# A change to a kernel

A Trainium2 kernel in Tile for eight cores. Each change is traced through the code before it is run; then its result is given, and at the end why.

## The inputs

From the reference program:

~~~python
kernel_name = 'mk_vit_tower_d2_tok_img512_r4_68f498'
~~~

The reference program's inputs, by name, type and shape, before any split over the cores:

~~~text
x: bfloat16 [64, 3, 64, 64]
L0_tok_W: bfloat16 [128, 768]
L0_tok_b: bfloat16 [128]
L0_attn_W_in: bfloat16 [512, 128]
L0_attn_b_in: bfloat16 [512]
L0_attn_W_out: bfloat16 [128, 256]
L0_attn_b_out: bfloat16 [128]
L0_ffn_Wg: bfloat16 [128, 8]
L0_ffn_W1: bfloat16 [8, 128, 128]
L0_ffn_b1: bfloat16 [8, 128]
L0_ffn_W2: bfloat16 [8, 128, 128]
L0_ffn_b2: bfloat16 [8, 128]
L0_ffn_gamma: bfloat16 [8, 128]
L0_ffn_beta: bfloat16 [8, 128]
L1_attn_Wq: bfloat16 [8, 128, 128]
L1_attn_bq: bfloat16 [8, 128]
L1_attn_Wk: bfloat16 [8, 128, 128]
L1_attn_bk: bfloat16 [8, 128]
L1_attn_Wv: bfloat16 [8, 128, 128]
L1_attn_bv: bfloat16 [8, 128]
L1_attn_Wo: bfloat16 [1024, 128]
L1_ffn_gate_w: bfloat16 [8, 128]
L1_ffn_biases: bfloat16 [8]
L1_ffn_w1: bfloat16 [8, 128, 256]
L1_ffn_w3: bfloat16 [8, 128, 256]
L1_ffn_w2: bfloat16 [8, 256, 128]
L1_ffn_sw1: bfloat16 [128, 256]
L1_ffn_sw3: bfloat16 [128, 256]
L1_ffn_sw2: bfloat16 [256, 128]
~~~

## The kernel

This version passes the check below.

~~~python
import math
import concourse.bass as bass
import concourse.tile as tile
from concourse import mybir
BF = mybir.dt.bfloat16
F32 = mybir.dt.float32
ALU = mybir.AluOpType
ACT = mybir.ActivationFunctionType
AX = mybir.AxisListType
PS = bass.MemoryType.PSUM
CORES = ("core_a", "core_b", "hbm")
def input_shard_spec():
    return {
        "x": (CORES, None, None, None),
        "L1_attn_Wq": (CORES, None, None),
        "L1_attn_bq": (CORES, None),
        "L1_attn_Wk": (CORES, None, None),
        "L1_attn_bk": (CORES, None),
        "L1_attn_Wv": (CORES, None, None),
        "L1_attn_bv": (CORES, None),
        "L1_attn_Wo": (CORES, None),
    }
def kernel(tc, ins, outs):
    nc = tc.nc
    ins = {k: v[tuple(slice(None) for _ in v.shape)] for k, v in ins.items()}
    outs = [v[tuple(slice(None) for _ in v.shape)] for v in outs]
    class InOrder:
        def __init__(self, eng):
            self.eng = eng
        def __getattr__(self, name):
            f = getattr(self.eng, name)
            def call(*a, **k):
                r = f(*a, **k)
                return tc.keep_in_program_order(r) if hasattr(r, "ins") else r
            return call
    PE, DVE, SC, GP = InOrder(nc.tensor), InOrder(nc.vector), InOrder(nc.scalar), InOrder(nc.gpsimd)
    from contextlib import ExitStack
    with ExitStack() as es:
        wp = es.enter_context(tc.tile_pool(name="wp", bufs=1))
        sp = es.enter_context(tc.tile_pool(name="sp", bufs=2))
        pres = es.enter_context(tc.tile_pool(name="pres", bufs=1, space=PS))
        ptp = es.enter_context(tc.tile_pool(name="ptp", bufs=2, space=PS))
        pa = es.enter_context(tc.tile_pool(name="pa", bufs=4, space=PS))
        def W(shape, dt, name):
            return wp.tile(shape, dt, name=name)
        MM = lambda out, lhsT, rhs, start=False, stop=False: PE.matmul(
            out, lhsT, rhs, start=start, stop=stop, skip_group_check=True)
        x96 = W([96, 1024], BF, "x96")
        xs = ins["x"].rearrange("b c (i p) w -> (b c i) (p w)", p=16)
        for hh, q in ((0, nc.sync), (1, nc.scalar)):
            q.dma_start(x96[:, hh * 512:(hh + 1) * 512], xs[:, hh * 512:(hh + 1) * 512])
        SC.preload_act_table_set("natural_log_exp_and_others")
        tokW = W([128, 768], BF, "tokW")
        nc.sync.dma_start(tokW[:], ins["L0_tok_W"])
        Win = W([128, 4, 128], BF, "Win")
        nc.sync.dma_start(Win[:], ins["L0_attn_W_in"].rearrange("(c p) d -> p c d", p=128))
        tokb = W([1, 128], BF, "tokb")
        nc.sync.dma_start(tokb[:], ins["L0_tok_b"].unsqueeze(0))
        bin_ = W([1, 512], BF, "bin_")
        nc.sync.dma_start(bin_[:], ins["L0_attn_b_in"].unsqueeze(0))
        Wout = W([128, 256], BF, "Wout")
        nc.sync.dma_start(Wout[:], ins["L0_attn_W_out"])
        bout = W([1, 128], BF, "bout")
        nc.sync.dma_start(bout[:], ins["L0_attn_b_out"].unsqueeze(0))
        qkv = {}
        for n in ("Wq", "Wk", "Wv"):
            t = W([128, 128], BF, n)
            nc.sync.dma_start(t[:], ins["L1_attn_" + n][0])
            qkv[n] = t
        Wo = W([128, 128], BF, "Wo")
        nc.sync.dma_start(Wo[:], ins["L1_attn_Wo"])
        Wg = W([128, 8], BF, "Wg")
        nc.sync.dma_start(Wg[:], ins["L0_ffn_Wg"])
        W1 = W([128, 8, 128], BF, "W1")
        nc.sync.dma_start(W1[:], ins["L0_ffn_W1"].rearrange("e d h -> d e h"))
        W2 = W([128, 8, 128], BF, "W2")
        nc.sync.dma_start(W2[:], ins["L0_ffn_W2"].rearrange("e h d -> h e d"))
        w1 = W([128, 9, 256], BF, "w1")
        nc.sync.dma_start(w1[:, 8, :], ins["L1_ffn_sw1"])
        nc.sync.dma_start(w1[:, 0:8, :], ins["L1_ffn_w1"].rearrange("e d h -> d e h"))
        w3 = W([128, 9, 256], BF, "w3")
        nc.sync.dma_start(w3[:, 8, :], ins["L1_ffn_sw3"])
        nc.sync.dma_start(w3[:, 0:8, :], ins["L1_ffn_w3"].rearrange("e d h -> d e h"))
        w2 = W([128, 9, 2, 128], BF, "w2")
        nc.sync.dma_start(w2[:, 8], ins["L1_ffn_sw2"].rearrange("(h c) d -> h c d", c=2))
        nc.sync.dma_start(w2[:, 0:8], ins["L1_ffn_w2"].rearrange("e (h c) d -> h e c d", c=2))
        def ident(t):
            GP.memset(t[:], 0.0)
            GP.affine_select(out=t[:], in_=t[:], compare_op=ALU.not_equal, fill=1.0, base=0,
                             pattern=[[-1, 128]], channel_multiplier=1)
        idb = W([128, 128], BF, "idb")
        ident(idb)
        idf = W([128, 128], F32, "idf")
        ident(idf)
        zt = W([128, 512], BF, "zt")
        DVE.memset(zt[:], 0.0)
        junk = pres.tile([128, 512], F32, name="junk")
        def warm(n, w=512):
            for _ in range(n):
                MM(junk[:, 0:w], zt[:, 0:128], zt[:, 0:w], start=True, stop=True)
        warm(4)
        warm(1, 320)
        ones = W([1, 256], BF, "ones")
        DVE.memset(ones[:], 1.0)
        nq = W([128, 1], F32, "nq")
        DVE.memset(nq[:], -0.25)
        bqv = W([1, 256], BF, "bqv")
        GP.dma_start(bqv[:, 0:128], ins["L1_attn_bq"])
        GP.dma_start(bqv[:, 128:256], ins["L1_attn_bv"])
        oh = W([8, 8, 128], BF, "oh")
        GP.memset(oh[:], 0.0)
        GP.affine_select(out=oh[:], in_=oh[:], compare_op=ALU.not_equal, fill=1.0, base=0,
                         pattern=[[-1, 8], [0, 128]], channel_multiplier=1)
        b1 = W([8, 128], BF, "b1")
        GP.dma_start(b1[:], ins["L0_ffn_b1"])
        b2 = W([1, 8, 128], BF, "b2")
        GP.dma_start(b2[:], ins["L0_ffn_b2"].unsqueeze(0))
        gam = W([8, 128], BF, "gam")
        GP.dma_start(gam[:], ins["L0_ffn_gamma"])
        bet = W([8, 128], BF, "bet")
        GP.dma_start(bet[:], ins["L0_ffn_beta"])
        gw = W([8, 128], BF, "gw")
        GP.dma_start(gw[:], ins["L1_ffn_gate_w"])
        gbias = W([1, 8], BF, "gbias")
        GP.dma_start(gbias[:], ins["L1_ffn_biases"].unsqueeze(0))
        def transp(srcs, pool=ptp, tag="tp"):
            pt = pool.tile([128, len(srcs), 128], BF, name="pt", tag=tag)
            for i, s in enumerate(srcs):
                PE.transpose(pt[:, i, 0:s.shape[0]], s, idb[0:s.shape[0], 0:s.shape[0]])
            return pt
        xr = W([96, 2, 4, 8, 16], BF, "xr")
        xT = W([128, 2, 3, 128], BF, "xT")
        WT = W([128, 6, 128], BF, "WT")
        xv = x96[:].rearrange("p (h y j z) -> p h j y z", h=2, y=8, j=4)
        res = pres.tile([128, 128], F32, name="res")
        px = []
        for hh in range(2):
            DVE.tensor_copy(xr[:, hh], xv[:, hh])
            px.append(pa.tile([128, 4, 96], BF, name="px", tag="a"))
            for j in range(4):
                PE.transpose(px[hh][:, j, :], xr[:, hh, j].rearrange("p y z -> p (y z)"), idb[0:96, 0:96])
        for hh in range(2):
            d = xT[:, hh].rearrange("p c (b i j) -> p c b i j", b=8, i=4)
            SC.copy(d, px[hh][:].rearrange("p j (b c i) -> p c b i j", b=8, c=3))
        pt = [transp([tokW[:, i * 128:(i + 1) * 128] for i in (3 * h, 3 * h + 1, 3 * h + 2)]) for h in range(2)]
        DVE.tensor_copy(WT[:, 0:3], pt[0][:])
        DVE.tensor_copy(WT[:, 3:6], pt[1][:])
        pwin = transp([Win[:, i, :] for i in range(4)], pa, "a")
        MM(res[:], ones[:, 0:128], tokb[:], start=True)
        for k in range(6):
            MM(res[:], xT[:, k % 2, k // 2, :], WT[:, k, :], stop=(k == 5))
        bin2 = W([1, 512], BF, "bin2")
        DVE.tensor_scalar(bin2[:, 0:256], bin_[:, 0:256], 2.0, None, ALU.mult)
        WinT = W([128, 4, 128], BF, "WinT")
        SC.mul(WinT[:, 0:2], pwin[:, 0:2], 2.0)
        SC.copy(WinT[:, 2:4], pwin[:, 2:4])
        pto = transp([Wout[:, i * 128:(i + 1) * 128] for i in range(2)], pa, "a")
        pqkv = transp([qkv["Wq"][:], qkv["Wk"][:], qkv["Wv"][:]])
        pb = pa.tile([128, 2, 2], BF, name="pb", tag="a")
        PE.transpose(pb[:, 0, 0:1], bqv[:, 0:128], idb[0:1, 0:1])
        PE.transpose(pb[:, 1, 0:1], bqv[:, 128:256], idb[0:1, 0:1])
        RT = 1e5 ** 0.5
        def rsqrt(out, var, bias=0.0):
            l = sp.tile([128, 1], F32, name="lnv")
            SC.activation(l[:], var, ACT.Ln, scale=1e5, bias=1.0)
            SC.activation(out, l[:], ACT.Exp, scale=-0.5, bias=bias)
        def diags(out, col):
            GP.affine_select(out=out[:], in_=col.unsqueeze(2).broadcast_to([128, 8, 128]), compare_op=ALU.is_equal,
                             fill=0.0, base=0, pattern=[[0, 8], [-1, 128]], channel_multiplier=1)
        def layernorm(n, src, want_lo=True):
            st = sp.tile([128, 6], F32, name="st" + n)
            DVE.bn_stats(st[:], src)
            mv = sp.tile([128, 2], F32, name="mv" + n)
            DVE.bn_aggr(mv[:], st[:])
            rs = sp.tile([128, 1], F32, name="rs" + n)
            rsqrt(rs[:], mv[:, 1:2])
            xc = sp.tile([128, 128], F32, name="xc" + n)
            DVE.tensor_scalar(xc[:], src, mv[:, 0:1], RT, ALU.subtract, ALU.mult)
            xh = sp.tile([128, 128], F32, name="xh" + n)
            DVE.tensor_scalar(xh[:], xc[:], rs[:], None, ALU.mult)
            pt = ptp.tile([128, 128], F32, name="ptx", tag="tp")
            PE.transpose(pt[:], xh[:], idf[:])
            hi = sp.tile([128, 128], BF, name="hi" + n)
            DVE.tensor_copy(hi[:], pt[:])
            lo = None
            if want_lo:
                lo = sp.tile([128, 128], BF, name="lo" + n)
                DVE.tensor_sub(lo[:], pt[:], hi[:])
            return hi, lo
        pg = pa.tile([128, 256], F32, name="pg", tag="a")
        ph = pa.tile([128, 256], F32, name="ph", tag="a")
        for c in (2, 3, 0, 1):
            o = (ph if c < 2 else pg)[:, (c % 2) * 128:(c % 2 + 1) * 128]
            MM(o, (bin2 if c < 2 else bin_)[:, c * 128:(c + 1) * 128], ones[:, 0:128], start=(c % 2 == 0))
        MM(ph[:], ones[:, 0:128], ones[:])
        warm(2)
        hi, lo = layernorm("1", res[:])
        SC.preload_act_table_set("exp_and_others")
        WoutT = W([128, 2, 128], F32, "WoutT")
        SC.mul(WoutT[:], pto[:], 0.25)
        for t in (hi, lo):
            for c in range(4):
                o = (ph if c < 2 else pg)[:, (c % 2) * 128:(c % 2 + 1) * 128]
                MM(o, WinT[:, c, :], t[:], stop=(t is lo))
        MM(res[:], ones[:, 0:128], bout[:])
        qkvT = W([128, 3, 128], BF, "qkvT")
        DVE.tensor_copy(qkvT[:], pqkv[:])
        bT = W([128, 2, 1], BF, "bT")
        DVE.tensor_copy(bT[:], pb[:, :, 0:1])
        pAM = pa.tile([128, 258], F32, name="pAM", tag="a")
        MM(pAM[:, 0:128], qkvT[:, 0, :], qkvT[:, 1, :], start=True)
        MM(pAM[:, 128:129], qkvT[:, 1, :], bT[:, 0, :], start=True)
        MM(pAM[:, 129:257], qkvT[:, 2, :], Wo[:], start=True)
        MM(pAM[:, 257:258], Wo[:], bT[:, 1, :], start=True, stop=True)
        th = sp.tile([128, 256], F32, name="th")
        SC.activation(th[:], ph[:], ACT.Tanh, scale=0.25, bias=nq[:])
        tg = sp.tile([128, 256], F32, name="tg")
        SC.activation(tg[:], pg[:], ACT.Tanh, scale=0.5)
        ga = sp.tile([128, 256], F32, name="ga")
        SC.activation(ga[:], tg[:], ACT.Copy, scale=-0.5, bias=0.5)
        GP.memset(ga[:, 0:256:16], 0.0)
        mineA = W([128, 258], BF, "mineA")
        SC.mul(mineA[:, 0:129], pAM[:, 0:129], 128.0 ** -0.5)
        SC.copy(mineA[:, 129:258], pAM[:, 129:258])
        SC.preload_act_table_set("natural_log_exp_and_others")
        pH = [pa.tile([128, 4, 128], F32, name="pH", tag="a") for _ in range(2)]
        u = sp.tile([128, 256], F32, name="u")
        gb = sp.tile([128, 256], F32, name="gb")
        H = [sp.tile([128, 128], F32, name="H%d" % c) for c in range(2)]
        sl = [slice(0, 128), slice(128, 256)]
        for c in range(2):
            DVE.scalar_tensor_tensor(u[:, sl[c]], th[:, sl[c]], 1.0, ph[:, sl[c]], ALU.add, ALU.max)
        for c in range(2):
            DVE.scalar_tensor_tensor(gb[:, sl[c]], tg[:, sl[c]], 1.0, u[:, sl[c]], ALU.add, ALU.mult)
        for i in range(2):
            MM(pH[i][:], b1[:], oh[:, 4 * i:4 * i + 4, :], start=True)
        warm(4)
        for c in range(2):
            DVE.tensor_tensor_scan(H[c][:], ga[:, sl[c]], gb[:, sl[c]], 0.0, ALU.mult, ALU.add)
            MM(res[:], H[c][:], WoutT[:, c, :], stop=(c == 1))
        bmask = W([128, 8, 16], BF, "bmask")
        GP.memset(bmask[:], 1.0)
        GP.affine_select(out=bmask[:], in_=bmask[:], compare_op=ALU.is_ge, fill=0.0, base=0,
                         pattern=[[-16, 8], [0, 16]], channel_multiplier=1)
        GP.affine_select(out=bmask[:], in_=bmask[:], compare_op=ALU.is_ge, fill=0.0, base=15,
                         pattern=[[16, 8], [0, 16]], channel_multiplier=-1)
        allA = W([128, 8, 258], BF, "allA")
        with tc.collective(replica_groups=[list(range(8))], shared_outs=[allA[:]], sems=1) as cc:
            (recv,) = cc.sems
            cc.remote_dma_broadcast_einops(allA[:], mineA[:], remote_sem=recv, repeat="R p f -> S p R f")
            cc.wait_inc(recv, 16, acquire=[allA[:]])
        pY = [pa.tile([128, 4, 128], F32, name="pY", tag="a") for _ in range(2)]
        for i in range(2):
            MM(pY[i][:], ones[:, 0:128], b2[:, 4 * i:4 * i + 4, :], start=True)
        warm(3)
        hi, lo = layernorm("2", res[:])
        pl = ptp.tile([128, 8], F32, name="pl", tag="tp")
        for e in range(8):
            MM(pH[e // 4][:, e % 4, :], W1[:, e, :], hi[:], stop=True)
            if e == 1:
                MM(pl[:], hi[:], Wg[:], start=True)
            if e == 3:
                MM(pl[:], lo[:], Wg[:], stop=True)
        hT = [W([128, 4, 128], BF, "hT%d" % i) for i in range(2)]
        for i in range(2):
            SC.activation(hT[i][:], pH[i][:], ACT.Relu)
        lg = sp.tile([128, 8], F32, name="lg")
        DVE.tensor_copy(lg[:], pl[:])
        mx = sp.tile([128, 8], F32, name="mx")
        DVE.max(mx[:], lg[:])
        o = [sp.tile([128, 8], BF, name="o%d" % k) for k in range(2)]
        for k in range(2):
            DVE.tensor_tensor(o[k][:], lg[:], mx[:, k:k + 1].broadcast_to([128, 8]), ALU.is_equal)
        o1f = sp.tile([128, 8], F32, name="o1f")
        DVE.tensor_tensor(o1f[:], lg[:], mx[:, 1:2].broadcast_to([128, 8]), ALU.is_equal)
        dm = sp.tile([128, 1], F32, name="dm")
        DVE.tensor_sub(dm[:], mx[:, 1:2], mx[:, 0:1])
        od = [W([128, 8, 128], BF, "od%d" % k) for k in range(2)]
        diags(od[0], o[0][:])
        def od1(e):
            DVE.tensor_scalar(od[1][:, e, :], idb[:], o1f[:, e:e + 1], None, ALU.mult)
        for e in range(4):
            od1(e)
        for e in range(8):
            MM(pY[e // 4][:, e % 4], hT[e // 4][:, e % 4], W2[:, e, :], stop=True)
        pn = ptp.tile([8, 2, 128], BF, name="pn", tag="tp")
        for k in range(2):
            PE.transpose(pn[:, k, :], o[k][:], idb[:])
        warm(3)
        ed = sp.tile([128, 1], F32, name="ed")
        SC.activation(ed[:], dm[:], ACT.Exp)
        ls = sp.tile([128, 1], F32, name="ls")
        SC.activation(ls[:], ed[:], ACT.Ln, bias=1.0)
        YE = [W([128, 4, 128], BF, "YE%d" % i) for i in range(2)]
        SC.copy(YE[0][:], pY[0][:])
        lng = sp.tile([128, 2], F32, name="lng")
        LR = 0.5 * math.log(1e5)
        DVE.tensor_scalar(lng[:, 0:1], ls[:], -1.0, LR, ALU.mult, ALU.add)
        DVE.tensor_scalar(lng[:, 1:2], dm[:], ls[:], LR, ALU.subtract, ALU.add)
        for e in range(4, 7):
            od1(e)
        g = sp.tile([128, 2], F32, name="g")
        SC.activation(g[:], lng[:], ACT.Exp)
        SC.copy(YE[1][:], pY[1][:])
        od1(7)
        oT = sp.tile([8, 2, 128], BF, name="oT")
        DVE.tensor_copy(oT[:], pn[:])
        c0 = sp.tile([128, 8], F32, name="c0")
        DVE.tensor_scalar(c0[:], o[0][:], g[:, 0:1], None, ALU.mult)
        oc = sp.tile([128, 8], BF, name="oc")
        DVE.scalar_tensor_tensor(oc[:], o[1][:], g[:, 1:2], c0[:], ALU.mult, ALU.add)
        py = [pa.tile([128, 128], F32, name="py", tag="a") for _ in range(2)]
        for e in range(8):
            MM(py[0][:], od[0][:, e, :], YE[e // 4][:, e % 4], start=(e == 0), stop=(e == 7))
        pGB = ptp.tile([128, 2, 128], F32, name="pGB", tag="tp")
        for k in range(2):
            MM(pGB[:, k, :], oT[:, k, :], gam[:], start=(k == 0), stop=(k == 1))
        GB = sp.tile([128, 2, 128], F32, name="GB")
        SC.copy(GB[:], pGB[:])
        pc = ptp.tile([8, 128], BF, name="pc", tag="tp")
        PE.transpose(pc[:], oc[:], idb[:])
        oTc = sp.tile([8, 128], BF, name="oTc")
        SC.mul(oTc[:], pc[:], 1.0 / RT)
        pgw = ptp.tile([128, 8], BF, name="pgw", tag="tp")
        PE.transpose(pgw[:], gw[:], idb[0:8, 0:8])
        gwT = W([128, 8], BF, "gwT")
        SC.copy(gwT[:], pgw[:])
        for e in range(8):
            MM(py[1][:], od[1][:, e, :], YE[e // 4][:, e % 4], start=(e == 0), stop=(e == 7))
            if e == 5:
                MM(res[:], oTc[:], bet[:])
        w = [sp.tile([128, 128], F32, name="w2k") for _ in range(2)]
        mv = [sp.tile([128, 2], F32, name="mv2k") for _ in range(2)]
        a2 = [sp.tile([128, 1], F32, name="a2k") for _ in range(2)]
        def slot_stats(k):
            st = sp.tile([128, 6], F32, name="st2k")
            DVE.bn_stats(st[:], py[k][:])
            DVE.bn_aggr(mv[k][:], st[:])
            rsqrt(a2[k][:], mv[k][:, 1:2], lng[:, k:k + 1])
        def slot_w(k):
            DVE.scalar_tensor_tensor(w[k][:], py[k][:], mv[k][:, 0:1], GB[:, k, :], ALU.subtract, ALU.mult)
        slot_stats(0)
        kbm = W([128, 8], BF, "kbm")
        DVE.tensor_copy(kbm[:], allA[:, :, 128])
        slot_w(0)
        mbs = sp.tile([128, 1], F32, name="mbs")
        DVE.reduce_sum(mbs[:], allA[:, :, 257], AX.X)
        mbd = sp.tile([128, 128], BF, name="mbd")
        DVE.tensor_copy(mbd[:], mbs[:].broadcast_to([128, 128]))
        slot_stats(1)
        slot_w(1)
        hA = sp.tile([128, 128], F32, name="hA")
        DVE.scalar_tensor_tensor(hA[:], w[0][:], a2[0][:], res[:], ALU.mult, ALU.add)
        h2 = sp.tile([128, 128], F32, name="h2")
        DVE.scalar_tensor_tensor(h2[:], w[1][:], a2[1][:], hA[:], ALU.mult, ALU.add)
        pk = ptp.tile([8, 128], BF, name="pk", tag="tp")
        PE.transpose(pk[:], kbm[:], idb[:])
        kbr = W([8, 128], BF, "kbr")
        SC.copy(kbr[:], pk[:])
        pG = [pa.tile([128, 2, 128], F32, name="pG", tag="a") for _ in range(4)]
        for i in range(4):
            MM(pG[i][:], kbr[:], oh[:, 2 * i:2 * i + 2, :], start=True)
        warm(3)
        MM(res[:], idf[:], h2[:], start=True)
        MM(res[:], mbd[:], idb[:])
        warm(3)
        hi, _ = layernorm("3", h2[:], want_lo=False)
        GT = W([128, 8, 8, 16], BF, "GT")
        for i in range(8):
            MM(pG[i // 2][:, i % 2, :], allA[:, i, 0:128], hi[:], stop=True)
        for i in range(4):
            d = GT[:, :, i * 2:(i + 1) * 2, :].rearrange("p b h q -> p h b q")
            (SC.copy if i % 2 == 0 else DVE.tensor_copy)(d, pG[i][:].rearrange("p h (b q) -> p h b q", b=8))
        Vm = W([128, 8, 128], BF, "Vm")
        pS = ptp.tile([128, 8, 16], F32, name="pS", tag="tp")
        for b in range(8):
            MM(pS[:, b, :], GT[:, b].rearrange("p h q -> p (h q)"), hi[:, b * 16:(b + 1) * 16], start=True, stop=True)
        pV = [pa.tile([128, 4, 128], F32, name="pV", tag="a") for _ in range(2)]
        for hf in range(2):
            MM(pV[hf][:], hi[:], allA[:, hf * 4:(hf + 1) * 4, 129:257], start=True, stop=True)
        warm(4)
        m8 = sp.tile([128, 8], F32, name="m8")
        DVE.reduce_max(m8[:], pS[:], AX.X)
        Sm = sp.tile([128, 8, 16], F32, name="Sm")
        DVE.tensor_sub(Sm[:], pS[:], m8[:].unsqueeze(2).broadcast_to([128, 8, 16]))
        Ex = sp.tile([128, 8, 16], F32, name="Ex")
        SC.activation(Ex[:], Sm[:], ACT.Exp)
        for hf in range(2):
            SC.copy(Vm[:, hf * 4:(hf + 1) * 4, :], pV[hf][:])
        s8 = sp.tile([128, 8], F32, name="s8")
        DVE.reduce_sum(s8[:], Ex[:], AX.X)
        r8 = sp.tile([128, 8], F32, name="r8")
        DVE.reciprocal(r8[:], s8[:])
        P = sp.tile([128, 8, 16], BF, name="P")
        DVE.tensor_mul(P[:], Ex[:], r8[:].unsqueeze(2).broadcast_to([128, 8, 16]))
        pT = ptp.tile([128, 8, 16], BF, name="pT", tag="tp")
        PE.transpose(pT[:].rearrange("p h q -> p (h q)"), P[:].rearrange("p b k -> p (b k)"), idb[:])
        PT = [W([128, 4, 8, 16], BF, "PT%d" % i) for i in range(2)]
        for i in range(2):
            DVE.tensor_mul(PT[i][:], pT[:, 4 * i:4 * i + 4, :].unsqueeze(2).broadcast_to([128, 4, 8, 16]),
                           bmask[:].unsqueeze(1).broadcast_to([128, 4, 8, 16]))
        for h in range(8):
            MM(res[:], PT[h // 4][:, h % 4].rearrange("p b q -> p (b q)"), Vm[:, h, :], stop=(h == 7))
        warm(5)
        hi, lo = layernorm("4", res[:])
        SC.preload_act_table_set("silu_and_others")
        dg = W([128, 8, 128], BF, "dg")
        EX = [[8], [0, 1], [2, 3], [4, 5], [6, 7]]
        U, V, S, HH, PY, Y = {}, {}, {}, {}, {}, {}
        def up(q):
            n = len(EX[q])
            t = pa.tile([128, 2, 2, 128], F32, name="pu", tag="a")
            U[q] = t[:, 0:n]
            if q == 0:
                V[q] = t[:, 1:2]
            else:
                t = pa.tile([128, 2, 2, 128], F32, name="pv", tag="a")
                V[q] = t[:]
            for wt, po in ((w1, U[q]), (w3, V[q])):
                for i, e in enumerate(EX[q]):
                    for c in range(2):
                        MM(po[:, i, c, :], wt[:, e, c:256:2], hi[:], start=True, stop=True)
        def silu(q):
            S[q] = sp.tile([128, 2, 2, 128], BF, name="su")
            SC.activation(S[q][:, 0:len(EX[q])], U[q], ACT.Silu)
        def gate(q):
            n = len(EX[q])
            HH[q] = sp.tile([128, 2, 2, 128], BF, name="hh")
            DVE.tensor_mul(HH[q][:, 0:n], S[q][:, 0:n], V[q])
        def down(q):
            if q:
                PY[q] = ptp.tile([128, 2, 128], F32, name="pyq", tag="tp")
            for i, e in enumerate(EX[q]):
                for c in range(2):
                    if q == 0:
                        MM(res[:], HH[q][:, i, c, :], w2[:, e, c, :], stop=(c == 1))
                    else:
                        MM(PY[q][:, i, :], HH[q][:, i, c, :], w2[:, e, c, :], start=(c == 0), stop=(c == 1))
        def out(q):
            for i, e in enumerate(EX[q]):
                MM(res[:], dg[:, e, :], Y[q][:, i, :])
        def evac(q, f):
            Y[q] = W([128, 2, 128], BF, "Y%d" % q)
            f(Y[q][:], PY[q][:])
        def tiny(n, w=1, dt=F32):
            return sp.tile([128, w], dt, name=n)
        up(1)
        silu(1)
        pl = ptp.tile([128, 16], F32, name="pl4", tag="tp")
        MM(pl[:, 8:16], ones[:, 0:128], gbias[:], start=True)
        for t in (hi, lo):
            MM(pl[:, 8:16], t[:], gwT[:], stop=(t is lo))
        MM(pl[:, 0:8], hi[:], gwT[:], start=True)
        MM(pl[:, 0:8], lo[:], gwT[:], stop=True)
        lg = tiny("lg4", 16)
        up(2)
        silu(2)
        gate(1)
        DVE.tensor_copy(lg[:], pl[:])
        mx = tiny("mx4", 8)
        DVE.max(mx[:], lg[:, 0:8])
        mb = tiny("mb4", 8)
        DVE.max(mb[:], lg[:, 8:16])
        t2 = tiny("t2", 2)
        SC.activation(t2[:], mx[:, 0:2], ACT.Tanh, scale=0.5)
        down(1)
        up(3)
        silu(3)
        o4 = sp.tile([128, 2, 8], F32, name="o4")
        DVE.tensor_tensor(o4[:], lg[:, 8:16].unsqueeze(1).broadcast_to([128, 2, 8]),
                          mb[:, 0:2].unsqueeze(2).broadcast_to([128, 2, 8]), ALU.is_equal)
        gate(2)
        tp = tiny("tp2", 2)
        DVE.tensor_scalar(tp[:], t2[:], 1.0, 1e-20, ALU.add, ALU.max)
        ct = sp.tile([128, 2, 8], F32, name="ct")
        DVE.tensor_mul(ct[:], o4[:], tp[:].unsqueeze(2).broadcast_to([128, 2, 8]))
        sm = tiny("sm")
        DVE.tensor_add(sm[:], tp[:, 0:1], tp[:, 1:2])
        cu = tiny("cu", 8)
        DVE.tensor_add(cu[:], ct[:, 0, :], ct[:, 1, :])
        rc = tiny("rc")
        DVE.reciprocal(rc[:], sm[:])
        evac(1, SC.copy)
        down(2)
        up(4)
        silu(4)
        gate(3)
        cw = tiny("cw", 8, BF)
        DVE.tensor_scalar(cw[:], cu[:], rc[:], None, ALU.mult)
        diags(dg, cw[:])
        evac(2, SC.copy)
        down(3)
        up(0)
        silu(0)
        gate(4)
        evac(3, SC.copy)
        gate(0)
        down(4)
        out(1)
        out(2)
        evac(4, SC.copy)
        out(3)
        out(4)
        down(0)
        fin = W([128, 128], BF, "fin")
        SC.copy(fin[:], res[:])
        every = W([64, 8, 2, 128], BF, "every")
        with tc.collective(replica_groups=[list(range(8))], shared_outs=[every[:]], sems=1) as cc:
            (recv,) = cc.sems
            cc.remote_dma_broadcast_einops(every[:], fin[:], remote_sem=recv, repeat="R (q s) f -> S q R s f", sizes={"s": 2})
            cc.wait_inc(recv, 16, acquire=[every[:]])
        nc.sync.dma_start(outs[0].rearrange("b n d -> (b n) d").rearrange("(r p s) d -> p r s d", p=64, s=2), every[:])
~~~

## The check

Each version is built for the chip and then run in the instruction-level simulator with its race detector on. The run must end, and the outputs must be finite and agree with the reference within bounds. A version can fail by a data race, a semaphore race, a deadlock, NaN or inf, wrong values, a read of memory that it has not written, or a refusal by the build. The simulator fills memory that was never written with NaN and refuses most reads of bytes that still belong to an earlier tile. Tile gives a tile its slot at its first write; tiles of one tag take their slots in the order in which the code first writes them, while other ready work may be reordered; a deadlock over slots is found when the kernel is built. The race detector takes semaphore waits and drains, with what follows from them, as order. Queue order serves between TensorE's matmuls and transposes, except in the row-tile case below; on another engine it does not order a compute instruction's write after an earlier compute instruction's read, whatever the distance. It also counts as data races, when nothing orders them, two engines on one PSUM bank and 32-partition quadrant, reads included; two matmuls from different row tiles of one tiling mode into one bank and quadrant; and two Pool instructions in which different Q7 cores both read or both write the same 16 partitions, the cores being counted from each operand's start partition. A wait on an engine's compute instruction covers its earlier compute instructions. Most reads of SBUF or PSUM bytes last written under another tensor's name are refused, padding included.

## Change 1, to the kernel above

~~~diff
--- before.py
+++ after.py
@@ -47,15 +47,14 @@
             out, lhsT, rhs, start=start, stop=stop, skip_group_check=True)
         x96 = W([96, 1024], BF, "x96")
         xs = ins["x"].rearrange("b c (i p) w -> (b c i) (p w)", p=16)
-        for hh, q in ((0, nc.sync), (1, nc.scalar)):
-            q.dma_start(x96[:, hh * 512:(hh + 1) * 512], xs[:, hh * 512:(hh + 1) * 512])
+        nc.sync.dma_start(x96[:], xs)
+        tokW = W([128, 768], BF, "tokW")
+        nc.scalar.dma_start(tokW[:], ins["L0_tok_W"])
         SC.preload_act_table_set("natural_log_exp_and_others")
-        tokW = W([128, 768], BF, "tokW")
-        nc.sync.dma_start(tokW[:], ins["L0_tok_W"])
+        tokb = W([1, 128], BF, "tokb")
+        nc.sync.dma_start(tokb[:], ins["L0_tok_b"].unsqueeze(0))
         Win = W([128, 4, 128], BF, "Win")
         nc.sync.dma_start(Win[:], ins["L0_attn_W_in"].rearrange("(c p) d -> p c d", p=128))
-        tokb = W([1, 128], BF, "tokb")
-        nc.sync.dma_start(tokb[:], ins["L0_tok_b"].unsqueeze(0))
         bin_ = W([1, 512], BF, "bin_")
         nc.sync.dma_start(bin_[:], ins["L0_attn_b_in"].unsqueeze(0))
         Wout = W([128, 256], BF, "Wout")
@@ -78,12 +77,6 @@
         w1 = W([128, 9, 256], BF, "w1")
         nc.sync.dma_start(w1[:, 8, :], ins["L1_ffn_sw1"])
         nc.sync.dma_start(w1[:, 0:8, :], ins["L1_ffn_w1"].rearrange("e d h -> d e h"))
-        w3 = W([128, 9, 256], BF, "w3")
-        nc.sync.dma_start(w3[:, 8, :], ins["L1_ffn_sw3"])
-        nc.sync.dma_start(w3[:, 0:8, :], ins["L1_ffn_w3"].rearrange("e d h -> d e h"))
-        w2 = W([128, 9, 2, 128], BF, "w2")
-        nc.sync.dma_start(w2[:, 8], ins["L1_ffn_sw2"].rearrange("(h c) d -> h c d", c=2))
-        nc.sync.dma_start(w2[:, 0:8], ins["L1_ffn_w2"].rearrange("e (h c) d -> h e c d", c=2))
         def ident(t):
             GP.memset(t[:], 0.0)
             GP.affine_select(out=t[:], in_=t[:], compare_op=ALU.not_equal, fill=1.0, base=0,
@@ -104,6 +97,8 @@
         DVE.memset(ones[:], 1.0)
         nq = W([128, 1], F32, "nq")
         DVE.memset(nq[:], -0.25)
+        ga = W([128, 256], F32, "ga")
+        DVE.memset(ga[:], 0.0)
         bqv = W([1, 256], BF, "bqv")
         GP.dma_start(bqv[:, 0:128], ins["L1_attn_bq"])
         GP.dma_start(bqv[:, 128:256], ins["L1_attn_bv"])
@@ -145,8 +140,8 @@
         pt = [transp([tokW[:, i * 128:(i + 1) * 128] for i in (3 * h, 3 * h + 1, 3 * h + 2)]) for h in range(2)]
         DVE.tensor_copy(WT[:, 0:3], pt[0][:])
         DVE.tensor_copy(WT[:, 3:6], pt[1][:])
+        MM(res[:], ones[:, 0:128], tokb[:], start=True)
         pwin = transp([Win[:, i, :] for i in range(4)], pa, "a")
-        MM(res[:], ones[:, 0:128], tokb[:], start=True)
         for k in range(6):
             MM(res[:], xT[:, k % 2, k // 2, :], WT[:, k, :], stop=(k == 5))
         bin2 = W([1, 512], BF, "bin2")
@@ -155,10 +150,6 @@
         SC.mul(WinT[:, 0:2], pwin[:, 0:2], 2.0)
         SC.copy(WinT[:, 2:4], pwin[:, 2:4])
         pto = transp([Wout[:, i * 128:(i + 1) * 128] for i in range(2)], pa, "a")
-        pqkv = transp([qkv["Wq"][:], qkv["Wk"][:], qkv["Wv"][:]])
-        pb = pa.tile([128, 2, 2], BF, name="pb", tag="a")
-        PE.transpose(pb[:, 0, 0:1], bqv[:, 0:128], idb[0:1, 0:1])
-        PE.transpose(pb[:, 1, 0:1], bqv[:, 128:256], idb[0:1, 0:1])
         RT = 1e5 ** 0.5
         def rsqrt(out, var, bias=0.0):
             l = sp.tile([128, 1], F32, name="lnv")
@@ -203,6 +194,10 @@
                 o = (ph if c < 2 else pg)[:, (c % 2) * 128:(c % 2 + 1) * 128]
                 MM(o, WinT[:, c, :], t[:], stop=(t is lo))
         MM(res[:], ones[:, 0:128], bout[:])
+        pqkv = transp([qkv["Wq"][:], qkv["Wk"][:], qkv["Wv"][:]])
+        pb = ptp.tile([128, 2, 2], BF, name="pb", tag="tp")
+        PE.transpose(pb[:, 0, 0:1], bqv[:, 0:128], idb[0:1, 0:1])
+        PE.transpose(pb[:, 1, 0:1], bqv[:, 128:256], idb[0:1, 0:1])
         qkvT = W([128, 3, 128], BF, "qkvT")
         DVE.tensor_copy(qkvT[:], pqkv[:])
         bT = W([128, 2, 1], BF, "bT")
@@ -216,12 +211,18 @@
         SC.activation(th[:], ph[:], ACT.Tanh, scale=0.25, bias=nq[:])
         tg = sp.tile([128, 256], F32, name="tg")
         SC.activation(tg[:], pg[:], ACT.Tanh, scale=0.5)
-        ga = sp.tile([128, 256], F32, name="ga")
-        SC.activation(ga[:], tg[:], ACT.Copy, scale=-0.5, bias=0.5)
-        GP.memset(ga[:, 0:256:16], 0.0)
+        SC.activation(ga[:].rearrange("p (s t) -> p s t", t=16)[:, :, 1:], tg[:].rearrange("p (s t) -> p s t", t=16)[:, :, 1:],
+                      ACT.Copy, scale=-0.5, bias=0.5)
         mineA = W([128, 258], BF, "mineA")
         SC.mul(mineA[:, 0:129], pAM[:, 0:129], 128.0 ** -0.5)
         SC.copy(mineA[:, 129:258], pAM[:, 129:258])
+        w3 = W([128, 9, 256], BF, "w3")
+        GP.tensor_copy(w3[:, 8, 0:1], mineA[:, 257:258])
+        nc.sync.dma_start(w3[:, 8, :], ins["L1_ffn_sw3"])
+        nc.sync.dma_start(w3[:, 0:8, :], ins["L1_ffn_w3"].rearrange("e d h -> d e h"))
+        w2 = W([128, 9, 2, 128], BF, "w2")
+        nc.sync.dma_start(w2[:, 8], ins["L1_ffn_sw2"].rearrange("(h c) d -> h c d", c=2))
+        nc.sync.dma_start(w2[:, 0:8], ins["L1_ffn_w2"].rearrange("e (h c) d -> h e c d", c=2))
         SC.preload_act_table_set("natural_log_exp_and_others")
         pH = [pa.tile([128, 4, 128], F32, name="pH", tag="a") for _ in range(2)]
         u = sp.tile([128, 256], F32, name="u")
@@ -289,19 +290,19 @@
         warm(3)
         ed = sp.tile([128, 1], F32, name="ed")
         SC.activation(ed[:], dm[:], ACT.Exp)
+        YE = [W([128, 4, 128], BF, "YE%d" % i) for i in range(2)]
+        SC.copy(YE[0][:], pY[0][:])
         ls = sp.tile([128, 1], F32, name="ls")
         SC.activation(ls[:], ed[:], ACT.Ln, bias=1.0)
-        YE = [W([128, 4, 128], BF, "YE%d" % i) for i in range(2)]
-        SC.copy(YE[0][:], pY[0][:])
         lng = sp.tile([128, 2], F32, name="lng")
         LR = 0.5 * math.log(1e5)
         DVE.tensor_scalar(lng[:, 0:1], ls[:], -1.0, LR, ALU.mult, ALU.add)
         DVE.tensor_scalar(lng[:, 1:2], dm[:], ls[:], LR, ALU.subtract, ALU.add)
         for e in range(4, 7):
             od1(e)
+        SC.copy(YE[1][:], pY[1][:])
         g = sp.tile([128, 2], F32, name="g")
         SC.activation(g[:], lng[:], ACT.Exp)
-        SC.copy(YE[1][:], pY[1][:])
         od1(7)
         oT = sp.tile([8, 2, 128], BF, name="oT")
         DVE.tensor_copy(oT[:], pn[:])
@@ -317,18 +318,13 @@
             MM(pGB[:, k, :], oT[:, k, :], gam[:], start=(k == 0), stop=(k == 1))
         GB = sp.tile([128, 2, 128], F32, name="GB")
         SC.copy(GB[:], pGB[:])
+        for e in range(8):
+            MM(py[1][:], od[1][:, e, :], YE[e // 4][:, e % 4], start=(e == 0), stop=(e == 7))
         pc = ptp.tile([8, 128], BF, name="pc", tag="tp")
         PE.transpose(pc[:], oc[:], idb[:])
         oTc = sp.tile([8, 128], BF, name="oTc")
-        SC.mul(oTc[:], pc[:], 1.0 / RT)
-        pgw = ptp.tile([128, 8], BF, name="pgw", tag="tp")
-        PE.transpose(pgw[:], gw[:], idb[0:8, 0:8])
-        gwT = W([128, 8], BF, "gwT")
-        SC.copy(gwT[:], pgw[:])
-        for e in range(8):
-            MM(py[1][:], od[1][:, e, :], YE[e // 4][:, e % 4], start=(e == 0), stop=(e == 7))
-            if e == 5:
-                MM(res[:], oTc[:], bet[:])
+        warm(2)
+        MM(res[:], oTc[:], bet[:])
         w = [sp.tile([128, 128], F32, name="w2k") for _ in range(2)]
         mv = [sp.tile([128, 2], F32, name="mv2k") for _ in range(2)]
         a2 = [sp.tile([128, 1], F32, name="a2k") for _ in range(2)]
@@ -342,6 +338,11 @@
         slot_stats(0)
         kbm = W([128, 8], BF, "kbm")
         DVE.tensor_copy(kbm[:], allA[:, :, 128])
+        SC.mul(oTc[:], pc[:], 1.0 / RT)
+        pk = ptp.tile([8, 128], BF, name="pk", tag="tp")
+        PE.transpose(pk[:], kbm[:], idb[:])
+        pgw = ptp.tile([128, 8], BF, name="pgw", tag="tp")
+        PE.transpose(pgw[:], gw[:], idb[0:8, 0:8])
         slot_w(0)
         mbs = sp.tile([128, 1], F32, name="mbs")
         DVE.reduce_sum(mbs[:], allA[:, :, 257], AX.X)
@@ -353,17 +354,17 @@
         DVE.scalar_tensor_tensor(hA[:], w[0][:], a2[0][:], res[:], ALU.mult, ALU.add)
         h2 = sp.tile([128, 128], F32, name="h2")
         DVE.scalar_tensor_tensor(h2[:], w[1][:], a2[1][:], hA[:], ALU.mult, ALU.add)
-        pk = ptp.tile([8, 128], BF, name="pk", tag="tp")
-        PE.transpose(pk[:], kbm[:], idb[:])
         kbr = W([8, 128], BF, "kbr")
         SC.copy(kbr[:], pk[:])
+        gwT = W([128, 8], BF, "gwT")
+        SC.copy(gwT[:], pgw[:])
         pG = [pa.tile([128, 2, 128], F32, name="pG", tag="a") for _ in range(4)]
         for i in range(4):
             MM(pG[i][:], kbr[:], oh[:, 2 * i:2 * i + 2, :], start=True)
-        warm(3)
+        warm(2)
         MM(res[:], idf[:], h2[:], start=True)
         MM(res[:], mbd[:], idb[:])
-        warm(3)
+        warm(1)
         hi, _ = layernorm("3", h2[:], want_lo=False)
         GT = W([128, 8, 8, 16], BF, "GT")
         for i in range(8):
@@ -407,19 +408,19 @@
         dg = W([128, 8, 128], BF, "dg")
         EX = [[8], [0, 1], [2, 3], [4, 5], [6, 7]]
         U, V, S, HH, PY, Y = {}, {}, {}, {}, {}, {}
-        def up(q):
-            n = len(EX[q])
+        def up_u(q):
             t = pa.tile([128, 2, 2, 128], F32, name="pu", tag="a")
-            U[q] = t[:, 0:n]
-            if q == 0:
-                V[q] = t[:, 1:2]
-            else:
-                t = pa.tile([128, 2, 2, 128], F32, name="pv", tag="a")
-                V[q] = t[:]
-            for wt, po in ((w1, U[q]), (w3, V[q])):
-                for i, e in enumerate(EX[q]):
-                    for c in range(2):
-                        MM(po[:, i, c, :], wt[:, e, c:256:2], hi[:], start=True, stop=True)
+            U[q] = t[:, 0:len(EX[q])]
+            V[q] = t[:, 1:2]
+            up(w1, U[q], q)
+        def up_v(q):
+            if q:
+                V[q] = pa.tile([128, 2, 2, 128], F32, name="pv", tag="a")[:]
+            up(w3, V[q], q)
+        def up(wt, po, q):
+            for i, e in enumerate(EX[q]):
+                for c in range(2):
+                    MM(po[:, i, c, :], wt[:, e, c:256:2], hi[:], start=True, stop=True)
         def silu(q):
             S[q] = sp.tile([128, 2, 2, 128], BF, name="su")
             SC.activation(S[q][:, 0:len(EX[q])], U[q], ACT.Silu)
@@ -444,64 +445,68 @@
             f(Y[q][:], PY[q][:])
         def tiny(n, w=1, dt=F32):
             return sp.tile([128, w], dt, name=n)
-        up(1)
+        up_u(1)
         silu(1)
+        up_v(1)
+        up_u(2)
+        silu(2)
         pl = ptp.tile([128, 16], F32, name="pl4", tag="tp")
-        MM(pl[:, 8:16], ones[:, 0:128], gbias[:], start=True)
         for t in (hi, lo):
-            MM(pl[:, 8:16], t[:], gwT[:], stop=(t is lo))
-        MM(pl[:, 0:8], hi[:], gwT[:], start=True)
-        MM(pl[:, 0:8], lo[:], gwT[:], stop=True)
+            MM(pl[:, 0:8], t[:], gwT[:], start=(t is hi))
+            MM(pl[:, 8:16], t[:], gwT[:])
+        MM(pl[:, 8:16], ones[:, 0:128], gbias[:], stop=True)
+        up_v(2)
+        gate(1)
         lg = tiny("lg4", 16)
-        up(2)
-        silu(2)
-        gate(1)
         DVE.tensor_copy(lg[:], pl[:])
         mx = tiny("mx4", 8)
         DVE.max(mx[:], lg[:, 0:8])
         mb = tiny("mb4", 8)
         DVE.max(mb[:], lg[:, 8:16])
+        up_u(3)
         t2 = tiny("t2", 2)
         SC.activation(t2[:], mx[:, 0:2], ACT.Tanh, scale=0.5)
-        down(1)
-        up(3)
         silu(3)
         o4 = sp.tile([128, 2, 8], F32, name="o4")
         DVE.tensor_tensor(o4[:], lg[:, 8:16].unsqueeze(1).broadcast_to([128, 2, 8]),
-                          mb[:, 0:2].unsqueeze(2).broadcast_to([128, 2, 8]), ALU.is_equal)
+                         mb[:, 0:2].unsqueeze(2).broadcast_to([128, 2, 8]), ALU.is_equal)
+        up_v(3)
+        down(1)
         gate(2)
         tp = tiny("tp2", 2)
-        DVE.tensor_scalar(tp[:], t2[:], 1.0, 1e-20, ALU.add, ALU.max)
+        GP.tensor_scalar(tp[:], t2[:], 1.0, 1e-20, ALU.add, ALU.max)
         ct = sp.tile([128, 2, 8], F32, name="ct")
-        DVE.tensor_mul(ct[:], o4[:], tp[:].unsqueeze(2).broadcast_to([128, 2, 8]))
+        GP.tensor_tensor(ct[:], o4[:], tp[:].unsqueeze(2).broadcast_to([128, 2, 8]), ALU.mult)
         sm = tiny("sm")
-        DVE.tensor_add(sm[:], tp[:, 0:1], tp[:, 1:2])
+        GP.tensor_tensor(sm[:], tp[:, 0:1], tp[:, 1:2], ALU.add)
         cu = tiny("cu", 8)
-        DVE.tensor_add(cu[:], ct[:, 0, :], ct[:, 1, :])
+        GP.tensor_tensor(cu[:], ct[:, 0, :], ct[:, 1, :], ALU.add)
+        cw = tiny("cw", 8, BF)
         rc = tiny("rc")
         DVE.reciprocal(rc[:], sm[:])
+        GP.tensor_scalar(cw[:], cu[:], rc[:], None, ALU.mult)
+        diags(dg, cw[:])
+        up_u(4)
+        silu(4)
         evac(1, SC.copy)
+        up_v(4)
         down(2)
-        up(4)
-        silu(4)
         gate(3)
-        cw = tiny("cw", 8, BF)
-        DVE.tensor_scalar(cw[:], cu[:], rc[:], None, ALU.mult)
-        diags(dg, cw[:])
+        up_u(0)
+        up_v(0)
+        silu(0)
         evac(2, SC.copy)
+        gate(4)
         down(3)
-        up(0)
-        silu(0)
-        gate(4)
         evac(3, SC.copy)
         gate(0)
-        down(4)
         out(1)
         out(2)
+        down(4)
         evac(4, SC.copy)
         out(3)
+        down(0)
         out(4)
-        down(0)
         fin = W([128, 128], BF, "fin")
         SC.copy(fin[:], res[:])
         every = W([64, 8, 2, 128], BF, "every")
~~~

### Trace

1. The hunks, in the diff's order.
 - Loads: `x96` becomes one DMA on sync, `tokW` moves to the scalar queue, `tokb` goes before `Win`, and the `w3`/`w2` loads leave the head.
 - `ga` becomes a `wp` tile [128,256] F32 with a DVE memset.
 - The `tokb` matmul into `res` moves above the `pwin` transposes.
 - `pqkv` and `pb` move below the `bout` matmul; `pb` goes from tag "a" to tag "tp".
 - The ACT Copy into `ga` writes [:, :, 1:] of 16×16 groups; the GP memset goes.
 - `w3` gets a GP copy of one column from `mineA`, then its DMAs; `w2` follows.
 - The `YE` copies swap with `ls` and `g` on ScalarE.
 - The `py[1]` matmuls move ahead of `pc`; `oTc`'s `SC.mul` and `pgw` leave; `warm(2)` and the `bet` matmul follow the `oTc` tile call.
 - After `kbm`: `SC.mul(oTc...)`, `pk`, `pgw`. Later: the `gwT` copy and smaller warm counts.
 - Layer 4: `up` is split, the router matmuls are reordered, small elementwise work goes to GP, and the tail is reordered.

2. Loads. `nc.sync.dma_start(x96[:], xs)` writes [96,1024] from a [96,1024] view, the same bytes as the two halves. `tokW` on the scalar queue is a plain HWDGE load, which the Trainium skill's DMA page permits from ACT. Readers of `x96`, `tokW`, `tokb` and `Win` come after their DMAs in the code. Closed.

3. `ga`. Does any column go unwritten? `DVE.memset(ga[:], 0.0)` fills 256 columns. ACT then writes columns 1..15 of each of 16 groups, from the same positions of `tg`. Columns 0, 16, ..., 240 stay zero, which is what `GP.memset(ga[:, 0:256:16], 0.0)` gave. The ACT write overlaps the memset, so Tile orders it, and the scan on DVE depends on both. The growth is 1 KiB in `wp` against 2 KiB less in `sp`. Closed.

4. Tag "tp" up to the second layernorm. First writes: `pt0`, `pt1`, `ptx` (1), `pqkv`, `pb`, `ptx` (2). With two slots, `ptx` takes `pt0`'s after the `WT` copy, `pqkv` takes `pt1`'s, and `pb` takes `ptx`'s after `hi` and `lo`. The second `ptx` needs `qkvT` read out of `pqkv`, and DVE issues that before layernorm 2. No cycle.

5. Tag "a" here: `px0`, `px1`, `pwin`, `pto`, `pg`, `ph`, `pAM`, `pH0`, `pH1`, `pY0`, `pY1`. `pg` and `ph` follow the `xT` copies and `pAM` follows the `WinT` copies. `pH0` follows `SC.mul(WoutT...)` and `pH1` follows `tg` or `mineA`. All of those readers are traced before the new writers. No cycle. The earlier `tokb` matmul with start=True still precedes the six accumulating ones.

6. `w3`. `GP.tensor_copy(w3[:, 8, 0:1], mineA[:, 257:258])` has SBUF operands of shape [128,1] in bf16, legal for GpSimd. The DMA to `w3[:, 8, :]` overlaps that byte range and is ordered after it. The remaining rows come from the second DMA, before any `up`. `w2` is wholly loaded too. Closed.

7. `YE`. `SC.copy(YE[0]...)` and `SC.copy(YE[1]...)` follow the `pY` matmuls, and the `py` matmuls follow both copies. `g` still precedes `c0`. Closed.

8. `oTc`. After the change the code reads, in order:
 `oTc = sp.tile([8, 128], BF, name="oTc")`
 `warm(2)`
 `MM(res[:], oTc[:], bet[:])`
 and then, after `slot_stats(0)` and the `kbm` copy, `SC.mul(oTc[:], pc[:], 1.0 / RT)`.
 Which write feeds the matmul's stationary operand? The old `SC.mul` directly after the tile call is a removed line, and the only remaining write is the later one. There is no loop around this code and no second call of it, so no earlier trip wrote the tile.

9. Could Tile put the write first? Its dependencies come from the order of accesses in the code: the matmul is a read with no prior writer, and `SC.mul` is a later write that must follow that read. Both also carry `keep_in_program_order` on their own engines, but the edge between the engines is write-after-read. Nothing can move the scaling ahead of the matmul.

10. What does the matmul find? A tile takes its slot at its first write, and at this read none has happened. `oTc` is the sole tile of its tag, so no earlier tile of that name wrote those bytes either. The operand is [8,128] of never-written memory, or of bytes under no valid owner. The read is met before any value could be compared. In effect it reads an unwritten tile on every schedule.

11. The neighbouring moves. `pc` is freed by the late `SC.mul`, `pk` takes the slot that `SC.copy(GB...)` frees, and `pgw` takes `pc`'s. `kbr` frees `pk` and `gwT` frees `pgw` before `ptx` (3) and `pS`. `hA` reads `res` on DVE after the `bet` matmul, and the start=True `idf` matmul comes later still. No slot cycle.

12. The router `pl`. `MM(pl[:, 0:8], hi..., start=True)` clears the bank's bits, as the Trainium skill's PSUM page describes. `pl[:, 8:16]` then overwrites at its first matmul and accumulates `lo` and `gbias`. `pl[:, 0:8]` had its bits set by its own first matmul, so `lo` adds. The values hold.

13. GP arithmetic. `tp`, `ct`, `sm`, `cu` and `cw` are SBUF tiles starting at partition 0, so every Q7 core stays on its own 16 partitions. `rc` on DVE waits for `sm`, and `cw` waits for `rc`. No PSUM operand is involved. Closed.

14. Layer 4 slots. Tag "a": `pu1`, `pv1`, `pu2`, `pv2`, `pu3` after `silu(1)`, `pv3` after `gate(1)`, `pu4` after `silu(2)`, `pv4` after `gate(2)`, `pu0` after `silu(3)`. Tag "tp": `pl4`, then four `pyq`; `down(3)` needs `evac(1)` and `down(4)` needs `evac(2)`, both traced earlier. `gate(0)` needs `down(3)` for its `hh` slot, also earlier. `out(4)` after `down(0)` still adds to `res`. Closed.

15. Weighing. One fault stands: the `bet` matmul reads `oTc` ahead of its only write, certain on every schedule. The forecast is a read of never-written memory. The form is less certain than the fault: the builder could report a missing slot as a refusal or a deadlock, or the NaN fill could be what is noticed.

Verdict before the run: it reads memory that it has not written, or goes out of bounds (chance of passing: 2 in 100).

### Result

The version read memory that it had not written, or went out of bounds.

~~~text
concourse.bass_interp.WorkerFailure: Worker process crashed during simulation: 1 (exit code 1), 2 (exit code 1), 3 (exit code 1), 4 (exit code 1), 5 (exit code 1), 6 (exit code 1), 7 (exit code 1), 8 (exit code 1)
Worker 1 raised RuntimeError: Attempt to read data for sbuf tensor oTc_455 (id: 90) accessed memory that's uninitialized
(The other workers' errors are in this exception's `raised`, and on stderr.)
~~~

## Trying a fix

Steps 8 to 10 found this fault. The tensor `oTc_455` (id: 90) that Worker 1 names is the tile `oTc`, read by the `bet` matmul before its only write. The matmul moves behind `SC.mul`, which keeps the delayed scaling that the change wanted.

~~~diff
--- before.py
+++ after.py
@@ -325,5 +325,4 @@
         oTc = sp.tile([8, 128], BF, name="oTc")
         warm(2)
-        MM(res[:], oTc[:], bet[:])
         w = [sp.tile([128, 128], F32, name="w2k") for _ in range(2)]
         mv = [sp.tile([128, 2], F32, name="mv2k") for _ in range(2)]
@@ -340,4 +339,5 @@
         DVE.tensor_copy(kbm[:], allA[:, :, 128])
         SC.mul(oTc[:], pc[:], 1.0 / RT)
+        MM(res[:], oTc[:], bet[:])
         pk = ptp.tile([8, 128], BF, name="pk", tag="tp")
         PE.transpose(pk[:], kbm[:], idb[:])
~~~

The matmul now depends on the completed scaling. TensorE waits there for ScalarE, whose `slot_stats(0)` needs only `py[0]` and `lng`, both earlier, so no cycle forms. `pgw` still takes the slot of `pc` after the scaling, and `hA` still follows the `bet` addition. No tile or byte is added. The remaining risk is a fault in the reordered layer 4 that the crash hid; its slots and accumulation bits recount cleanly. Chance of passing: 91 in 100.

The patched version passed the check.

The run confirms that the matmul behind `SC.mul` closes the refused read and that the check finds no second fault behind it; the patched version was not run on a chip. The patch cures the fault and keeps the delayed scaling. It adds an order: the `pk` transpose, next in TensorE's program order, now queues behind a matmul that waits for the scaling. A place after `pgw`, before `hA`, would also serve.

## Why change 1 failed

The deciding rule is the check's own, that unwritten memory may as a rule not be read; the code supplies the order. In the passing kernel `SC.mul(oTc[:], pc[:], 1.0 / RT)` stood between the tile call and the matmul at `e == 5`, which therefore waited for it. A chip (not run) would be harmed too: by the code, the matmul would multiply whatever SBUF held by `bet` and add it to `res`.

The trace in hindsight. Steps 8 to 10 decided it, and they hold.

Step 15's doubt about the form is settled: the build succeeded, and the simulator refused the read as uninitialized, not as NaN. The moved loads, `ga`, slot orders, router and Pool arithmetic of steps 2 to 7 and 11 to 14 stand unchanged in the patched version, which passed. No step rested on left-out lines.

To carry over. When a change moves a write of a tile later in a Tile kernel, or a reader earlier, check that each reader that needs that write still comes after it in the code, because a reader traced first does not wait for the write and the write waits for it.
